# A change to a kernel

A Trainium2 kernel in raw Bass. Each change is traced through the code before it is run; then its result is given, and at the end why.

## The inputs

From the reference program:

~~~python
kernel_name = 'mk_seq_postln_d2_jaxref_r8_0048f4'
~~~

The reference program's inputs, by name, type and shape:

~~~text
L0_attn_x: float32 [2, 1024, 128]
L0_attn_w_q: float32 [128, 1024]
L0_attn_w_kv: float32 [128, 2048]
L0_attn_w_out: float32 [1024, 128]
L0_attn_b_out: float32 [128]
L0_attn_scale: float32 [1, 16, 1, 1]
L0_ffn_gate_w: float32 [8, 128]
L0_ffn_wg: float32 [8, 512, 128]
L0_ffn_wu: float32 [8, 512, 128]
L0_ffn_wd: float32 [8, 128, 512]
L1_attn_a_log: float32 [128, 16]
L1_attn_b: float32 [128, 16]
L1_attn_c: float32 [128, 16]
L1_attn_dt_w: float32 [128, 128]
L1_attn_dt_b: float32 [128]
L1_attn_conv_w: float32 [128, 1, 3]
L1_attn_conv_b: float32 [128]
L1_ffn_router_w: float32 [8, 128]
L1_ffn_w_fc: float32 [8, 512, 128]
L1_ffn_w_proj: float32 [8, 128, 512]
L1_ffn_shared_fc: float32 [512, 128]
L1_ffn_shared_proj: float32 [128, 512]
~~~

## The kernel

This version passes the check below. Parts that the changes do not touch are left out, as marked.

~~~python
import concourse.bass as bass
from concourse import mybir
from contextlib import ExitStack
F32 = mybir.dt.float32
F16 = mybir.dt.float16
BF16 = mybir.dt.bfloat16
U32 = mybir.dt.uint32
ALU = mybir.AluOpType
ACT = mybir.ActivationFunctionType
AX = mybir.AxisListType.X
P = 128
B, S, D = 2, 1024, 128
# ... lines 13 to 16 left out
E = 8
FF = 512
NC = FF // P
DS = 16
# ... lines 21 to 23 left out
def wait(eng, sem, count):
    if not isinstance(count, int) or count > 0:
        eng.wait_ge(sem, count)
# ... lines 27 to 57 left out
def before(place, s, n=PJ):
# ... lines 59 to 79 left out
class Constants:
    def __init__(self, nc, t, io, sb, sem):
        self.t, self.io = t, io
# ... lines 83 to 88 stand in the diff
        t, io = self.t, self.io
        loads = ((self.al[:, :], "a_log"), (self.bb[:, :], "b"), (self.cc[:, :], "c"), (t["dtw"][:, :], "dtwT"),
                 (t["dtb"][:, :], "dt_b"), (t["cvw"][:, :], "conv_w"), (t["cvb"][:, :], "conv_b"),
                 (t["gate"][:, :], "gateT"), (t["router"][:, :], "routerT"))
        for dst, name in loads:
# ... lines 94 to 119 stand in the diff
        eng.wait_ge(self.s_loaded, 16 * 9)
        eng.tensor_scalar(self.na[:, :], self.al[:, :], -1.0, None, ALU.mult).then_inc(s_sum, 1)
        eng.scalar_tensor_tensor(out=t["bc"][:, :], in0=self.bb[:, :], scalar=DT_RANGE / 2, in1=self.cc[:, :], op0=ALU.mult,
                                 op1=ALU.mult).then_inc(s_sum, 1)
# ... lines 124 to 127 left out
        eng.tensor_tensor(self.na[:, :], self.mxa[:, :], self.ln[:, :], ALU.add).then_inc(s_sum, 1)
        eng.wait_ge(s_sum, 5)
        eng.tensor_scalar(t["A_step"][:, :], self.na[:, :], -DT_RANGE / 2, None, ALU.mult).then_inc(s_sum, 1)
        eng.tensor_scalar(t["A_least"][:, :], self.na[:, :], -DT_MIN - DT_RANGE / 2, None, ALU.mult).then_inc(s_sum, 1)
        eng.tensor_scalar(t["dtb_half"][:, :], t["dtb"][:, :], 0.5, None, ALU.mult).then_inc(s_sum, 1)
# ... lines 133 to 137 left out
def attention(nc, io, t):
    es = ExitStack()
    sem = Semaphores(nc, "at")
    def sb(name, shape, dt):
        return es.enter_context(nc.sbuf_tensor(name, shape, dt))
    def ps(name, shape, dt):
        return es.enter_context(nc.psum_tensor(name, shape, dt))
    with es:
# ... lines 146 to 177 left out
        s_loaded = {k: sem("s_ld_" + k) for k in ("x", "wo", "scl")}
# ... lines 179 to 219 left out
        constants = Constants(nc, t, io, sb, sem)
        block = es.enter_context(nc.Block())
        def heads(eng, emit, constants=None):
# ... lines 223 to 246 left out
        def _(eng):
            for c in range(WCH):
                eng.dma_start(w_f32[:, chunk(c)], io["wqkv"][:, chunk(c)]).then_inc(s_w_loaded[c], 16)
                if c == 0:
                    for m in range(2):
                        cs = slice(S * m, S * m + S)
                        eng.dma_start(xT_f32[:, cs], io["xT"][:, cs]).then_inc(s_x_loaded[m], 16)
                    eng.dma_start(scl[:, :], io["scale"].partition_broadcast(P)).then_inc(s_loaded["scl"], 16)
            eng.dma_start(wo[:, :], io["wout"]).then_inc(s_loaded["wo"], 16)
            eng.dma_start(t["x"][:, :, :], io["x"].rearrange("(t p) d -> p t d", p=P)).then_inc(s_loaded["x"], 16)
            eng.dma_start(bout[:, :], io["b_out"].partition_broadcast(P)).then_inc(s_loaded["x"], 16)
            constants.sync(eng)
            def load(i):
                wait(eng, s_up_low, 2 * i)
# ... lines 261 to 266 stand in the diff
            def m0_free(h, j, i, s, here=0):
                wait(eng, s_squares, 8 * h + j)
# ... lines 269 to 310 left out
            def av(i, s):
# ... lines 312 to 321 left out
                for kt in range(KT):
                    tile = bat * 8 + kh * KT + kt
                    for r in range(2):
# ... lines 325 to 327 left out
                        first = kh == 0 and kt == 0 and r == 0
# ... lines 329 to 387 left out
            eng.wait_ge(s_loaded["wo"], 16)
# ... lines 389 to 391 left out
        def _(eng):
            def read_proj(h, hb, j):
                J, G, g, b = 8 * h + j, 4 * h + j // 2, j // 2, j // 2 % 2
                r = 2 * (j % 2)
                wait(eng, s_projected, J + 1)
# ... lines 397 to 418 left out
            def exps(i, s):
# ... lines 420 to 424 left out
                eng.activation(Pr[:, n % PB, :, :], SC[s % 2][:, :, :], ACT.Exp,
                               bias=cur_nesc[:, b:b + 1],
                               scale=cur_esc[:, b:b + 1]).then_inc(s_exps, 1)
# ... lines 428 to 468 left out
        def _(eng):
# ... lines 470 to 511 left out
            def start_residual():
                eng.wait_ge(s_loaded["x"], 32)
                eng.tensor_tensor(t["x"][:, :, :], t["x"][:, :, :],
                                  bout[:, :].unsqueeze(1).to_broadcast([P, NT, D]), ALU.add).then_inc(s_residual, 1)
            def read_out(i, s):
# ... lines 517 to 523 left out
                eng.tensor_tensor(Ob[:, 2 * u:2 * u + 2, DH * b:DH * b + DH], o[:, :, 0:DH],
                                  rden[:, u % 4, :].unsqueeze(2).to_broadcast([P, 2, DH]), ALU.mult).then_inc(
                                      s_outputs, 1)
            def add_out(i, u):
                wait(eng, s_out_product, 8 * i + u + 1)
                acc = t["x"][:, 2 * u:2 * u + 2, :]
                eng.tensor_tensor(acc, acc, out_bank(i, u).rearrange("p (r c) -> p r c", r=2),
                                  ALU.add).then_inc(s_out_added, 1)
            def head_scale(b, h):
                wait(eng, s_exps, SLOTS * (h - 1))
                eng.tensor_copy(cur_esc[:, b:b + 1], esc[:, bass.ds(h, 1)]).then_inc(s_head_scale, 1)
                eng.tensor_scalar(cur_nesc[:, b:b + 1], esc[:, bass.ds(h, 1)], -1.0, None, ALU.mult).then_inc(
# ... lines 536 to 593 left out
        def _(eng):
# ... lines 595 to 601 left out
            def inverse_norms(h, hb, g):
# ... lines 603 to 605 left out
                eng.tensor_tensor(rn[:, b, :, :], ss2[:, b, :, :],
                                  half[:, 0:1].unsqueeze(2).to_broadcast([P, 4, 2]), ALU.pow).then_inc(s_inverse_norms, 1)
# ... lines 608 to 637 left out
            for m in (t["ident16"], t["ident32"]):
                eng.affine_select(out=m[:, :], in_=m[:, :], compare_op=ALU.not_equal, fill=1.0, base=0,
                                  pattern=[[-1, P]], channel_multiplier=1).then_inc(s_ident, 1)
# ... lines 641 to 648 left out
            heads(eng, slot, constants.gpsimd)
    sem.end()
# ... lines 651 to 661 stand in the diff
SHARED_0 = 2 * TILES
SPARSE_2 = SHARED_0 + TB
SHARED_1 = SPARSE_2 + TILES
# ... lines 665 to 674 stand in the diff
def sorted_tile(u):
    for phase, first in enumerate(SORTED_FIRST):
        if first <= u < first + TILES:
            return phase, u - first
    return None
def sorted_before(u):
    return sum(sorted_tile(v) is not None for v in range(u))
def shared_tile(u):
    for b, first in enumerate((SHARED_0, SHARED_1)):
# ... lines 684 to 687 left out
    return sum(shared_tile(v) is not None for v in range(u))
# ... lines 689 to 691 left out
def chunk_tiles(c):
    return slice(CHUNK * c, min(CHUNK * c + CHUNK, TILES))
def mixtures(nc, io, t, out):
    es = ExitStack()
    sem = Semaphores(nc, "mx")
    with es:
        def sb(name, shape, dt):
            return es.enter_context(nc.sbuf_tensor(name, shape, dt))
        x, xs, ys = t["x"], t["xs"], t["ys"]
        xT = sb("xT", [P, T], F32)
        xl = sb("xl", [P, T], F16)
        w1h = [sb(f"w1h{c}", [P, (E + 1) * P], F16) for c in range(NC)]
        w1l = [sb(f"w1l{c}", [P, (E + 1) * P], F16) for c in range(NC)]
# ... lines 705 to 712 stand in the diff
        yb = sb("yb", [P, YR, D], F32)
        yg = sb("yg", [P, 2, TB, D], F32)
        scratch = sb("scratch", [P, 3 + NEA, S], F32)
# ... lines 716 to 718 left out
        st = sb("st", [P, HR, S], F32)
        diag = sb("diag", [P, DS, P], F32)
# ... lines 721 to 724 left out
        ix = sb("ix", [P, B, TB, 8], U32)
        ixf = sb("ixf", [P, B, 2, TB], F32)
        df, ex, e1 = (sb(n, [P, B, TB], F32) for n in ("df", "ex", "e1"))
        pk = sb("pk", [P, B, 2, TB], F32)
        hot = sb("hot", [P, 2, TB, E], F32)
        over = sb("over", [P, E, E], F32)
        tiles, cum, base = (sb(n, [P, E], F32) for n in ("tiles", "cum", "base"))
        pos = sb("pos", [P, TB, E], F32)
# ... lines 733 to 740 stand in the diff
        YB = [es.enter_context(nc.psum_tensor(f"YB{i}", [P, 512], F32)) for i in range(2)]
        DB = es.enter_context(nc.psum_tensor("DB", [P, 512], F32))
# ... lines 743 to 745 left out
        (s_stats, s_mv, s_ve, s_rstd, s_nmr, s_rows, s_turned, s_xT, s_xl, s_state_added) = (
            sem(n) for n in ("stats", "mv", "ve", "rstd", "nmr", "rows", "turned", "xT", "xl", "state_added"))
        (s_logits, s_largest, s_differences, s_indices, s_index_values, s_one_hot, s_mask, s_exp, s_denominator,
         s_first_weight, s_second_weight, s_ranks, s_over, s_tile_counts, s_tile_ends, s_bases, s_positions,
         s_products, s_slot_values, s_slots, s_past, s_owners, s_weight_offsets) = (
            sem(n) for n in ("logits", "largest", "differences", "indices", "index_values", "one_hot", "mask", "exp",
                             "denominator", "first_weight", "second_weight", "ranks", "over", "tile_counts",
                             "tile_ends", "bases", "positions", "products", "slot_values", "slots", "past", "owners",
                             "weight_offsets"))
# ... lines 755 to 760 stand in the diff
         s_down_products, s_down_read, s_shared_added, s_combined, s_out) = (
            sem(n) for n in ("sorted_turned", "sorted_read", "gate_products", "up_products", "activated", "hidden",
                             "squared", "down_products", "down_read", "shared_added", "combined", "out"))
        (s_convolved, s_step_products, s_sigmoids, s_step_inputs, s_decays, s_states, s_state_products) = (
            sem(n) for n in ("convolved", "step_products", "sigmoids", "step_inputs", "decays", "states",
                             "state_products"))
        block = es.enter_context(nc.Block())
        def turn_bank(l, b, h):
            return (UB if l == 2 else YB)[h]
        def route_bank(ph):
            return (DB, XB, UB[0], UB[0])[ph]
        @block.sync
        def _(eng):
            def load(ph, c):
                J = TILES * ph
# ... lines 776 to 787 stand in the diff
                for h in range(2):
                    eng.wait_ge(s_rows, TB * n + 4 * h + 4)
                    at = TB * b + 4 * h
                    eng.dma_start(rows[:, 4 * h:4 * h + 4, :], x[:, at:at + 4, :]).then_inc(s_out, 16)
            eng.dma_start(stage, io["up1"]).then_inc(s_w1_loaded, 16)
# ... lines 793 to 823 stand in the diff
                    elif l == 2:
                        eng.wait_ge(s_hidden, 2 * TILES)
                        eng.wait_ge(s_positions, b + 2)
                        eng.wait_ge(s_over, b + 2)
                    elif n:
                        eng.wait_ge(s_xT, 2 * (n - 1) + h + 1)
                    for r in range(4):
                        mm = eng.transpose(turn_bank(l, b, h)[:, P * r:P * r + P], x[:, TB * b + 4 * h + r, :],
                                           t["ident32"][:, :])
                    mm.then_inc(s_turned, 1)
# ... lines 834 to 851 left out
            def sorted_turn(u):
                ph, j = sorted_tile(u)
                J = TILES * ph + j
                if j % CHUNK == 0:
                    eng.wait_ge(s_sorted_loaded[j // CHUNK], 16 * ph + 16)
# ... lines 857 to 859 left out
                wait(eng, s_sorted_read, J)
# ... lines 861 to 874 left out
            def up_products(u):
# ... lines 876 to 889 left out
                if l == 0:
                    wait(eng, s_hidden, u - 1)
                else:
                    wait(eng, s_activated, u - 1)
# ... lines 894 to 901 left out
                mm.then_inc(s_gate_products, 1)
# ... lines 903 to 909 left out
            def down_products(u):
# ... lines 911 to 914 left out
                if l == 0:
                    if u + LAG2 >= 2 * TILES:
                        eng.wait_ge(s_hidden, u + 1)
                else:
                    wait(eng, s_squared, u + 1 - 2 * TILES)
                if u == SHARED_0:
                    eng.wait_ge(s_wd1_loaded, 16 * NC)
                wait(eng, s_down_read, sorted_before(u))
# ... lines 923 to 928 left out
            def step_products(b):
                eng.wait_ge(s_convolved, 3 * b + 3)
                eng.wait_ge(s_xT, 2 * norm_number(1, b) + 2)
                for h in range(2):
                    eng.matmul(turn_bank(1, b, h)[:, :], t["dtw"][:, :], xf[:, 512 * h:512 * h + 512], start=True,
                               stop=True).then_inc(s_step_products, 1)
            def state_products(b, n):
                N = DS * b + n
                if n == 0:
                    eng.wait_ge(s_sigmoids, 2 * b + 2)
                    wait(eng, s_state_added, 2 * b)
                    eng.wait_ge(s_diag, DS)
                eng.wait_ge(s_states, N + 1)
                for k in range(TB):
                    mm = eng.matmul(YB[k // 4][:, P * (k % 4):P * (k % 4) + P], st[:, N % HR, P * k:P * k + P],
                                    diag[:, n, :], start=n == 0 and k % 4 == 0, stop=n == DS - 1 and k % 4 == 3,
                                    skip_group_check=True)
                mm.then_inc(s_state_products, 1)
# ... lines 947 to 955 left out
            for u in range(SHARED_0 + LAG2):
                if u + 1 < SHARED_0:
                    sorted_turn(u + 1)
                if u < SHARED_0:
# ... lines 960 to 969 stand in the diff
            turn(1, 1)
            ranks(2)
            for u in range(SHARED_0, SPARSE_2 + LAG2):
                if u < SPARSE_2:
                    up_products(u)
                if u >= SHARED_0 + LAG2:
# ... lines 976 to 985 left out
            for u in range(SPARSE_2, UNITS + LAG2):
# ... lines 987 to 992 left out
                for n in states_behind(u):
                    state_products(1, n)
                if u == TURN_2:
                    turn(2, 1)
                    logits(3)
                if u == TURN_2 + 2:
# ... lines 999 to 1014 stand in the diff
            def split_high(ph):
                l, b = ph // 2, ph % 2
                eng.wait_ge(s_rows, TB * norm_number(2 * l, b) + TB)
                eng.activation(split[:, b, :, 0:D], x[:, TB * b:TB * b + TB, :], ACT.Copy).then_inc(s_split_high, 1)
# ... lines 1019 to 1027 left out
            def sorted_read(u):
                J = sorted_before(u)
                eng.wait_ge(s_sorted_turned, J + 1)
                wait(eng, s_gate_products, u - 2)
                wait(eng, s_up_products, min(u - 2, 2 * TILES))
                eng.activation(xgT[:, u % HR, :, :].rearrange("p m s -> p (m s)"), XB[:, :].bitcast(F16)[:, 0:2 * P],
                               ACT.Copy).then_inc(s_sorted_read, 1)
            def activate(u):
# ... lines 1036 to 1042 stand in the diff
                wait(eng, s_down_products, u - HR + 1)
                eng.activation(hid[:, u % HR, :], act[:, u % 2, :], ACT.Square).then_inc(s_squared, 1)
            def down_read(u):
                J = sorted_before(u)
                eng.wait_ge(s_down_products, u + 1)
                wait(eng, s_y_stored[J % YR], 16 * (J // YR))
                eng.activation(yb[:, J % YR, :], DB[:, 0:D], ACT.Copy).then_inc(s_down_read, 1)
            def sigmoids(b):
                wait(eng, s_decays, DS * b)
                for h in range(2):
                    eng.wait_ge(s_step_products, 2 * b + h + 1)
                    eng.activation(sg[:, 512 * h:512 * h + 512], turn_bank(1, b, h)[:, :], ACT.Tanh,
                                   bias=t["dtb_half"][:, 0:1], scale=0.5).then_inc(s_sigmoids, 1)
            def decays(b, n):
                N = DS * b + n
                eng.wait_ge(s_sigmoids, 2 * b + 2)
                wait(eng, s_states, N - NEA + 1)
                eng.activation(ea[:, N % NEA, :], sg, ACT.Exp, bias=t["A_least"][:, n:n + 1],
                               scale=t["A_step"][:, n:n + 1]).then_inc(s_decays, 1)
# ... lines 1062 to 1070 left out
            for u in range(SHARED_0 + LAG2):
                if u + 1 < SHARED_0:
                    sorted_read(u + 1)
                if u < SHARED_0:
                    activate(u)
                if u >= LAG2:
# ... lines 1077 to 1088 stand in the diff
            rows(1, 1)
            read(1, 1)
            split_high(2)
            weights(2)
            for u in range(SHARED_0, SPARSE_2):
                activate(u)
                if u == STEP_1:
                    sigmoids(1)
# ... lines 1097 to 1121 left out
        def _(eng):
            def statistics(l, b, halves=range(2)):
                n = norm_number(l, b)
                for h in halves:
                    ks = range(4 * h, 4 * h + 4)
                    for k in ks:
                        if l in (1, 3):
                            eng.wait_ge(s_combined, 2 * TB * (l - 1 + b) + TB * h + 4 + k % 4 + 1)
# ... lines 1130 to 1136 left out
                    eng.tensor_scalar(ve[:, b, 4 * h:4 * h + 4], mv[:, b, 4 * h:4 * h + 4, 1], EPS, None,
                                      ALU.add).then_inc(s_ve, 1)
            def shifts(l, b, halves=range(2)):
                n = norm_number(l, b)
                for h in halves:
                    hs = slice(4 * h, 4 * h + 4)
                    eng.wait_ge(s_rstd, 2 * n + h + 1)
                    eng.scalar_tensor_tensor(out=nmr[:, b, hs], in0=mv[:, b, hs, 0], scalar=-1.0, in1=rstd[:, b, hs],
                                             op0=ALU.mult, op1=ALU.mult).then_inc(s_nmr, 1)
            def split_low(ph):
                b = ph % 2
                eng.wait_ge(s_split_high, ph + 1)
                eng.tensor_tensor(split[:, b, :, D:2 * D], x[:, TB * b:TB * b + TB, :], split[:, b, :, 0:D],
                                  ALU.subtract).then_inc(s_split_low, 1)
            def choose(ph):
# ... lines 1152 to 1159 left out
                    eng.max_index(ix[:, b, k, :], mx[:, b, k, :], lg[:, k, :]).then_inc(s_indices, 1)
                eng.wait_ge(s_indices, TB * ph + TB)
# ... lines 1162 to 1167 stand in the diff
                                  ALU.is_equal).then_inc(s_one_hot, 1)
                eng.wait_ge(s_one_hot, ph + 1)
                eng.tensor_tensor(t["mask"][:, b, 0:TB * E].rearrange("p (k e) -> p k e", e=E), hot[:, 0, :, :],
                                  hot[:, 1, :, :], ALU.add).then_inc(s_mask, 1)
            def probabilities(ph):
                b = ph % 2
                eng.wait_ge(s_exp, ph + 1)
                eng.tensor_scalar(e1[:, b, :], ex[:, b, :], 1.0, None, ALU.add).then_inc(s_denominator, 1)
# ... lines 1176 to 1178 left out
                eng.tensor_tensor(pk[:, b, 1, :], ex[:, b, :], pk[:, b, 0, :], ALU.mult).then_inc(s_second_weight, 1)
            def place(ph):
# ... lines 1181 to 1185 left out
                eng.tensor_tensor(over[:, :, :], count.unsqueeze(2).to_broadcast([P, E, E]),
                                  t["starts"][:, :].unsqueeze(1).to_broadcast([P, E, E]), ALU.is_gt).then_inc(s_over, 1)
                eng.wait_ge(s_over, ph + 1)
                eng.tensor_reduce(tiles[:, :], over[:, :, :], AX, ALU.add).then_inc(s_tile_counts, 1)
                eng.wait_ge(s_tile_counts, ph + 1)
                eng.tensor_tensor_scan(cum[:, :], t["ones"][:, :], tiles[:, :], 0.0, ALU.mult,
                                       ALU.add).then_inc(s_tile_ends, 1)
                eng.wait_ge(s_tile_ends, ph + 1)
                eng.tensor_tensor(base[:, :], cum[:, :], tiles[:, :], ALU.subtract).then_inc(s_bases, 1)
                eng.wait_ge(s_bases, ph + 1)
                eng.scalar_tensor_tensor(out=pos[:, :, :], in0=base[:, :].unsqueeze(1).to_broadcast([P, TB, E]),
                                         scalar=float(P), in1=rank, op0=ALU.mult, op1=ALU.add).then_inc(s_positions, 1)
                eng.wait_ge(s_positions, ph + 1)
                eng.tensor_tensor(prod[:, :, :, :], hot[:, :, :, :],
                                  pos[:, :, :].unsqueeze(1).to_broadcast([P, 2, TB, E]), ALU.mult).then_inc(
                                      s_products, 1)
                eng.wait_ge(s_products, ph + 1)
# ... lines 1203 to 1215 stand in the diff
                eng.wait_ge(s_w1_high, m + 1)
# ... lines 1217 to 1222 stand in the diff
            def hidden(u):
# ... lines 1224 to 1230 stand in the diff
                xk = x[:, TB * b + k, :]
# ... lines 1232 to 1238 stand in the diff
                    for i in range(4 * h, 4 * h + 4):
                        if k:
                            eng.wait_ge(s_combined, 2 * TB * ph + TB * h + i % 4 + 1)
                        xi = x[:, TB * b + i, :]
                        eng.scalar_tensor_tensor(out=xi, in0=yg[:, k, i, :], scalar=pk[:, b, k, i:i + 1], in1=xi,
                                                 op0=ALU.mult, op1=ALU.add).then_inc(s_combined, 1)
# ... lines 1245 to 1248 left out
            def add_states(b):
                wait(eng, s_state_products, DS * b + DS)
                for h in range(2):
                    at = TB * b + 4 * h
                    eng.tensor_tensor(x[:, at:at + 4, :], x[:, at:at + 4, :],
                                      YB[h][:, :].rearrange("p (r c) -> p r c", r=4), ALU.add).then_inc(
# ... lines 1255 to 1260 left out
            def convolve(b):
                xs = xT[:, b * S:b * S + S]
                eng.wait_ge(s_xT, 2 * norm_number(1, b) + 2)
                eng.tensor_scalar(xf, xs, t["cvw"][:, 1:2], t["cvb"][:, 0:1], ALU.mult, ALU.add).then_inc(
                    s_convolved, 1)
                eng.wait_ge(s_convolved, 3 * b + 1)
                eng.scalar_tensor_tensor(out=xf[:, 1:S], in0=xs[:, 0:S - 1], scalar=t["cvw"][:, 0:1], in1=xf[:, 1:S],
                                         op0=ALU.mult, op1=ALU.add).then_inc(s_convolved, 1)
                eng.wait_ge(s_convolved, 3 * b + 2)
                eng.scalar_tensor_tensor(out=xf[:, 0:S - 1], in0=xs[:, 1:S], scalar=t["cvw"][:, 2:3],
                                         in1=xf[:, 0:S - 1], op0=ALU.mult, op1=ALU.add).then_inc(s_convolved, 1)
            def step_inputs(b):
                eng.wait_ge(s_sigmoids, 2 * b + 2)
                eng.wait_ge(s_convolved, 3 * b + 3)
                wait(eng, s_states, DS * b)
                eng.scalar_tensor_tensor(out=us, in0=sg, scalar=1.0 + 2.0 * DT_MIN / DT_RANGE, in1=xf, op0=ALU.add,
                                         op1=ALU.mult).then_inc(s_step_inputs, 1)
            def scan(b, n):
                N = DS * b + n
                eng.wait_ge(s_step_inputs, b + 1)
                eng.wait_ge(s_decays, N + 1)
                wait(eng, s_state_products, N - HR + 1)
                eng.tensor_tensor_scan(st[:, N % HR, :], ea[:, N % NEA, :], us, 0.0, ALU.mult, ALU.add).then_inc(
                    s_states, 1)
# ... lines 1285 to 1296 left out
            for u in range(SHARED_0):
                hidden(u)
                if u < 2 * NC:
                    w1_low(u)
# ... lines 1301 to 1317 stand in the diff
            combine(1, 0)
            statistics(1, 1, (0,))
# ... lines 1320 to 1328 left out
            convolve(1)
            add_shared(SHARED_0)
            add_shared(SHARED_0 + 1)
            step_inputs(1)
            for n in range(DS):
# ... lines 1334 to 1339 stand in the diff
            choose(3)
            split_low(3)
            probabilities(3)
            place(3)
# ... lines 1344 to 1349 stand in the diff
            shifts(3, 1)
        @block.gpsimd
        def _(eng):
            def inverse_deviations(l, b):
                n = norm_number(l, b)
                for h in range(2):
                    hs = slice(4 * h, 4 * h + 4)
# ... lines 1357 to 1401 stand in the diff
    ctx = ExitStack()
    with ctx:
        def sb(name, shape, dt):
            return ctx.enter_context(nc.sbuf_tensor(name, shape, dt))
        t = {
            "x": sb("x", [P, NT, D], F32),
            "ident16": sb("ident16", [P, P], F16),
            "ident32": sb("ident32", [P, P], F32),
# ... lines 1410 to 1415 stand in the diff
            "iota": sb("iota", [P, TILES], F32),
            "starts": sb("starts", [P, E], F32),
            "w0h": [sb(f"w0h{c}", [P, E * P], F16) for c in range(2 * NC)],
            "w0l": [sb(f"w0l{c}", [P, E * P], F16) for c in range(2 * NC)],
# ... lines 1420 to 1422 left out
            "dtw": sb("dtw", [P, D], F32),
            "dtb": sb("dtb", [P, 1], F32),
            "dtb_half": sb("dtb_half", [P, 1], F32),
            "cvw": sb("cvw", [P, 3], F32),
            "cvb": sb("cvb", [P, 1], F32),
# ... lines 1428 to 1435 stand in the diff
def layout(inputs):
    import numpy as np
    a = {k: np.asarray(v) for k, v in inputs.items()}
    x = a["L0_attn_x"].reshape(T, D)
    wq = a["L0_attn_w_q"].reshape(D, H, DH)
    wkv = a["L0_attn_w_kv"].reshape(D, 2, H, DH)
    def up(w):
        return w.reshape(-1, NC, P, D).transpose(3, 1, 0, 2).reshape(D, -1)
# ... lines 1444 to 1469 left out
def kernel(**inputs):
# ... lines 1471 to 1475 left out
    io = {k[3:]: nc.dram_tensor(k, a.shape, mybir.dt.from_np(a.dtype), kind="ExternalInput").ap()
# ... lines 1477 to 1480 left out
~~~

## The check

Each version is built for the chip and then run in the instruction-level simulator with its race detector on. The run must end, and the outputs must be finite and agree with the reference within bounds. A version can fail by a data race, a semaphore race, a deadlock, NaN or inf, wrong values, a read of memory that it has not written, or a refusal by the build. The simulator fills memory that was never written with NaN and refuses most reads of bytes that still belong to an earlier tile.

## Change 1, to the kernel above

~~~diff
--- before.py
+++ after.py
@@ -83,6 +83,8 @@
         self.al, self.ab, self.na, self.en, self.ln, self.mxa, self.bb, self.cc = (
             sb("c_" + n, [P, DS], F32) for n in ("al", "ab", "na", "en", "ln", "mxa", "bb", "cc"))
         self.int_iota = sb("int_iota", [P, TILES], mybir.dt.int32)
+        self.int_pad = sb("int_pad", [P, TILES], mybir.dt.int32)
+        self.int_token = sb("int_token", [P, TB], mybir.dt.int32)
         self.s_loaded, self.s_down, self.s_zero, self.s_cleared, self.s_made, self.s_sum, self.s_exp = (
             sem(n) for n in ("c_loaded", "c_down", "c_zero", "c_cleared", "c_made", "c_sum", "c_exp"))
     def sync(self, eng):
@@ -94,26 +96,36 @@
             eng.dma_start(dst, io[name]).then_inc(self.s_loaded, 16)
         for c in range(NC):
             eng.dma_start(t["wd0"][c][:, :], io["wd0"][:, E * P * c:E * P * c + E * P]).then_inc(self.s_down, 16)
-        eng.wait_ge(self.s_zero, 1)
-        for b in range(B):
-            eng.dma_start(t["xs"][b].rearrange("(j p) c -> p j c", p=P),
+        eng.wait_ge(self.s_zero, 4)
+        for rows in t["xs"]:
+            rows = rows.rearrange("(j p) c -> p j c", p=P)
+            eng.dma_start(rows[:, :, 0:2 * D],
                           t["zero"][:, :].unsqueeze(1).to_broadcast([P, TILES, 2 * D])).then_inc(self.s_cleared, 16)
-        eng.wait_ge(self.s_loaded, 16 * len(loads))
+            eng.dma_start(rows[:, :, 2 * D:ROW], t["pad"][:, :, :].bitcast(F16)).then_inc(self.s_cleared, 16)
+    def sync_ended(self, eng):
+        eng.wait_ge(self.s_loaded, 16 * 9)
         eng.wait_ge(self.s_down, 16 * NC)
-        eng.wait_ge(self.s_cleared, 16 * B)
+        eng.wait_ge(self.s_cleared, 16 * 2 * len(self.t["xs"]))
     def clear(self, eng):
-        eng.memset(self.t["zero"][:, :], 0.0).then_inc(self.s_zero, 1)
+        t = self.t
+        eng.memset(t["zero"][:, :], 0.0).then_inc(self.s_zero, 1)
+        eng.iota(self.int_pad[:, :], pattern=[[P, TILES]], base=2 * S, channel_multiplier=1).then_inc(self.s_zero, 1)
+        eng.memset(t["pad"][:, :, 1], -1.0).then_inc(self.s_zero, 1)
+        eng.wait_ge(self.s_zero, 3)
+        eng.tensor_copy(t["pad"][:, :, 0], self.int_pad[:, :]).then_inc(self.s_zero, 1)
     def gpsimd(self, eng):
         t = self.t
         eng.iota(self.int_iota[:, :], pattern=[[1, TILES]], base=0, channel_multiplier=0).then_inc(self.s_made, 1)
         eng.memset(t["ones16"][:, :], 1.0).then_inc(self.s_made, 1)
         eng.memset(t["ones"][:, :], 1.0).then_inc(self.s_made, 1)
         eng.memset(t["mask"][:, :, :], 0.0).then_inc(self.s_made, 1)
-        eng.wait_ge(self.s_made, 4)
+        eng.iota(self.int_token[:, :], pattern=[[P, TB]], base=S, channel_multiplier=1).then_inc(self.s_made, 1)
+        eng.wait_ge(self.s_made, 5)
         eng.tensor_copy(t["iota"][:, :], self.int_iota[:, :]).then_inc(self.s_made, 1)
+        eng.tensor_copy(t["token"][:, :], self.int_token[:, :]).then_inc(self.s_made, 1)
         eng.affine_select(out=t["tri16"][:, :], in_=t["ones16"][:, :], compare_op=ALU.is_gt, fill=0.0, base=0,
                           pattern=[[1, P]], channel_multiplier=-1).then_inc(self.s_made, 1)
-        eng.wait_ge(self.s_made, 5)
+        eng.wait_ge(self.s_made, 7)
         eng.tensor_scalar(t["starts"][:, :], t["iota"][:, 0:E], float(P), None, ALU.mult).then_inc(self.s_made, 1)
     def vector(self, eng):
         t, s_sum = self.t, self.s_sum
@@ -261,6 +273,7 @@
                 eng.dma_start(wst[:, :], io["up0"][:, bass.ds(2 * FF * i, 2 * FF)]).then_inc(s_up_loaded, 16)
             for i in range(H // 2):
                 load(i)
+            constants.sync_ended(eng)
         @block.tensor
         def _(eng):
             ident16, ident32 = t["ident16"], t["ident32"]
@@ -651,11 +664,17 @@
 TB = NT // B
 TILES = 23
 SORTED = TILES * P
+ROW = 2 * D + 4
 LAG2 = 2
 CHUNK = 6
 CHUNKS = 4
+FREE_1 = 7
+NORM_3 = 10
+FREE_3 = TILES - 2
+RETURN_2_AT = (9, 10, 11, 12)
+RETURN_AT = (1, 5, 11, 17)
 HR = 3
-YR = 8
+YR = 12
 NEA = 4
 DT_MIN = 0.001
 DT_RANGE = 0.1 - 0.001
@@ -665,10 +684,22 @@
 SPARSE_3 = SHARED_1 + TB
 UNITS = SPARSE_3 + TILES
 SORTED_FIRST = (0, TILES, SPARSE_2, SPARSE_3)
-TURN_1 = SHARED_0 - 2
+TURN_1 = 33
+CONVOLVE_0 = TURN_1 + 1
+STEP_0 = TURN_1 + 3
+TANH_0 = STEP_0 + 1
+SCAN_0 = TANH_0 + 1
 STEP_1 = SHARED_0 + 3
 AHEAD = 10
 TURN_2 = SPARSE_2 + 5
+def scans_beside(u):
+    return range(u - SCAN_0, u - SCAN_0 + 1) if u >= SCAN_0 else ()
+def states_beside(u):
+    return range(u - SCAN_0 - 3, u - SCAN_0 - 2) if u >= SCAN_0 + 3 else ()
+def decays_beside(u):
+    if u == TANH_0:
+        return range(0, 2)
+    return range(u - TANH_0 + 1, u - TANH_0 + 2) if u > TANH_0 else ()
 def states_behind(u):
     n = AHEAD + 2 * (u - SPARSE_2)
     return range(n, n + 2) if AHEAD <= n < DS else ()
@@ -705,8 +736,10 @@
         wd1 = [sb(f"wd1{c}", [P, (E + 1) * P], F32) for c in range(NC)]
         up = ((t["w0h"], t["w0l"]), (w1h, w1l))
         wd = (t["wd0"], wd1)
-        split = sb("split", [P, B, TB, 2 * D], F16)
-        xg = sb("xg", [P, TILES, 2 * D], F16)
+        split = sb("split", [P, B, TB, ROW], F16)
+        address = split[:, :, :, 2 * D:ROW].bitcast(F32)
+        xg = sb("xg", [P, TILES, ROW], F16)
+        sender = xg[:, :, 2 * D:ROW].bitcast(F32)
         xgT = sb("xgT", [P, HR, 2, P], F16)
         act = sb("act", [P, 2, FF], F32)
         hid = sb("hid", [P, HR, FF], F32)
@@ -733,8 +766,10 @@
         prod = sb("prod", [P, 2, TB, E], F32)
         slot_values = sb("slot_values", [P, 2, TB], F32)
         slots = sb("slots", [P, B, 2, TB], U32)
-        past = sb("past", [1, TILES, E], F32)
-        owner = sb("owner", [1, TILES], F32)
+        past = sb("past", [P, TILES, E], F32)
+        owner = sb("owner", [P, B, TILES], F32)
+        is_first = sb("is_first", [P, TILES], F32)
+        dest = sb("dest", [P, B, TILES], U32)
         at_w = sb("at_w", [1, B, TILES], mybir.dt.int32)
         AB = [es.enter_context(nc.psum_tensor(f"AB{i}", [P, 512], F32)) for i in range(2)]
         UB = [es.enter_context(nc.psum_tensor(f"UB{i}", [P, 512], F32)) for i in range(2)]
@@ -755,6 +790,8 @@
         s_split_high, s_split_low = sem("split_high"), sem("split_low")
         s_scattered = [sem(f"scattered{i}") for i in range(4)]
         s_gathered = [[sem(f"gathered{i}_{h}") for h in range(2)] for i in range(4)]
+        s_tokens, s_first_choices, s_is_first, s_dest, s_gated = (
+            sem(n) for n in ("tokens", "first_choices", "is_first", "dest", "gated"))
         s_sorted_loaded = [sem(f"sorted_loaded{c}") for c in range(CHUNKS)]
         s_y_stored = [sem(f"y_stored{r}") for r in range(YR)]
         (s_sorted_turned, s_sorted_read, s_gate_products, s_up_products, s_activated, s_hidden, s_squared,
@@ -776,12 +813,17 @@
                 js = chunk_tiles(c)
                 eng.wait_ge(s_scattered[ph], 16 * 2 * TB)
                 wait(eng, s_sorted_turned, J - TILES + js.stop)
-                rows = xs[ph % 2].rearrange("(j p) c -> p j c", p=P)
+                wait(eng, s_dest, CHUNKS * (ph - 1) + c + 1)
+                rows = xs[ph].rearrange("(j p) c -> p j c", p=P)
                 eng.dma_start(xg[:, js, :], rows[:, js, :]).then_inc(s_sorted_loaded[c], 16)
-            def store(ph, j):
-                J = TILES * ph + j
-                eng.wait_ge(s_down_read, J + 1)
-                eng.dma_start(ys[ph % 2][P * j:P * j + P, :], yb[:, J % YR, :]).then_inc(s_y_stored[J % YR], 16)
+            def load_rows(ph, h):
+                for r in range(YR):
+                    wait(eng, s_y_stored[r], 16 * len(range(r, TILES * ph + TILES, YR)))
+                wait(eng, s_combined, 2 * TB * ph)
+                rows = ys[ph][0:2 * S].rearrange("(k i p) d -> p k i d", k=2, p=P)
+                for k in range(2):
+                    eng.dma_start(yg[:, k, 4 * h:4 * h + 4, :], rows[:, k, 4 * h:4 * h + 4, :]).then_inc(
+                        s_gathered[ph][h], 16)
             def store_out(b):
                 n = norm_number(3, b)
                 rows = out[b].rearrange("(t p) d -> p t d", p=P)
@@ -793,31 +835,22 @@
             for c in range(NC):
                 cs = slice((E + 1) * P * c, (E + 1) * P * c + (E + 1) * P)
                 eng.dma_start(wd1[c][:, :], io["wd1"][:, cs]).then_inc(s_wd1_loaded, 16)
-            for c in range(CHUNKS):
-                load(0, c)
-            for j in range(TILES):
-                store(0, j)
-                if j in (14, 17, 20):
-                    load(1, (j - 14) // 3)
-            load(1, 3)
-            for j in range(TILES):
-                store(1, j)
-            for c in range(CHUNKS):
-                load(2, c)
-            for j in range(TILES):
-                store(2, j)
-            for c in range(CHUNKS):
-                load(3, c)
-            for j in range(TILES):
-                store(3, j)
+            for ph in range(4):
+                for c in range(CHUNKS):
+                    load(ph, c)
+                if ph:
+                    load_rows(ph - 1, 0)
+                    load_rows(ph - 1, 1)
+            load_rows(3, 0)
+            load_rows(3, 1)
             for b in range(B):
                 store_out(b)
             eng.wait_ge(s_out, 16 * 2 * B)
         @block.tensor
         def _(eng):
-            def turn(l, b):
+            def turn(l, b, halves=range(2)):
                 n = norm_number(l, b)
-                for h in range(2):
+                for h in halves:
                     eng.wait_ge(s_rows, TB * n + 4 * h + 4)
                     if (l, b) == (1, 1):
                         eng.wait_ge(s_state_added, h + 1)
@@ -960,10 +993,14 @@
                     up_products(u)
                 if u >= LAG2:
                     down_products(u - LAG2)
-                if u == TURN_1:
-                    turn(1, 0)
-            step_products(0)
-            for n in range(DS):
+                if u in (TURN_1, TURN_1 + 1):
+                    turn(1, 0, (u - TURN_1,))
+                if u == STEP_0:
+                    step_products(0)
+                if u < SHARED_0:
+                    for n in states_beside(u):
+                        state_products(0, n)
+            for n in range(SHARED_0 - SCAN_0 - 3, DS):
                 state_products(0, n)
             turn(2, 0)
             logits(2)
@@ -999,16 +1036,16 @@
                     ranks(3)
         @block.scalar
         def _(eng):
-            def rows(l, b):
+            def rows(l, b, halves=range(2)):
                 n = norm_number(l, b)
-                for k in range(TB):
+                for k in range(4 * halves[0], 4 * halves[-1] + 4):
                     eng.wait_ge(s_nmr, 2 * n + k // 4 + 1)
                     xk = x[:, TB * b + k, :]
                     eng.activation(xk, xk, ACT.Identity, bias=nmr[:, b, k:k + 1], scale=rstd[:, b, k:k + 1]).then_inc(
                         s_rows, 1)
-            def read(l, b):
+            def read(l, b, halves=range(2)):
                 n = norm_number(l, b)
-                for h in range(2):
+                for h in halves:
                     eng.wait_ge(s_turned, 2 * n + h + 1)
                     at = b * S + 512 * h
                     eng.activation(xT[:, at:at + 512], turn_bank(l, b, h)[:, :], ACT.Copy).then_inc(s_xT, 1)
@@ -1036,7 +1073,10 @@
                 eng.wait_ge(s_gate_products, u + 1)
                 if u < 2 * TILES:
                     wait(eng, s_hidden, u - 1)
-                    eng.activation(act[:, u % 2, :], AB[u % 2][:, :], ACT.Silu).then_inc(s_activated, 1)
+                    if u < TANH_0:
+                        eng.activation(act[:, u % 2, :], AB[u % 2][:, :], ACT.Silu).then_inc(s_activated, 1)
+                    else:
+                        eng.activation(act[:, u % 2, :], AB[u % 2][:, :], ACT.Tanh, scale=0.5).then_inc(s_activated, 1)
                     return
                 eng.activation(act[:, u % 2, :], AB[u % 2][:, :], ACT.Relu).then_inc(s_activated, 1)
                 eng.wait_ge(s_activated, u + 1)
@@ -1077,12 +1117,16 @@
                     down_read(u - LAG2)
                 if u < 2 * NC:
                     w1_high(u)
-                if u == TURN_1 - 2:
-                    rows(1, 0)
-                if u == TURN_1:
-                    read(1, 0)
-            sigmoids(0)
-            for n in range(DS):
+                if u in (TURN_1 - 1, TURN_1):
+                    rows(1, 0, (u - TURN_1 + 1,))
+                if u in (TURN_1, TURN_1 + 1):
+                    read(1, 0, (u - TURN_1,))
+                if u == TANH_0 - 1:
+                    sigmoids(0)
+                if u < SHARED_0:
+                    for n in decays_beside(u):
+                        decays(0, n)
+            for n in range(SHARED_0 - TANH_0 + 1, DS):
                 decays(0, n)
             rows(2, 0)
             read(2, 0)
@@ -1162,6 +1206,7 @@
                 eng.tensor_copy(ixf[:, b, :, :], ix[:, b, :, 0:2].rearrange("p t k -> p k t")).then_inc(
                     s_index_values, 1)
                 eng.wait_ge(s_index_values, ph + 1)
+                eng.tensor_copy(address[:, b, :, 1], ixf[:, b, 0, :]).then_inc(s_first_choices, 1)
                 iota = t["iota"][:, 0:E].unsqueeze(1).unsqueeze(1).to_broadcast([P, 2, TB, E])
                 eng.tensor_tensor(hot[:, :, :, :], iota,
                                   ixf[:, b, :, :].unsqueeze(3).to_broadcast([P, 2, TB, E]),
@@ -1203,13 +1248,13 @@
                 eng.tensor_reduce(slot_values[:, :, :], prod[:, :, :, :], AX, ALU.add).then_inc(s_slot_values, 1)
                 eng.wait_ge(s_slot_values, ph + 1)
                 eng.tensor_copy(slots[:, b, :, :], slot_values[:, :, :]).then_inc(s_slots, 1)
-                eng.tensor_tensor(past[:, :, :], cum[0:1, :].unsqueeze(1).to_broadcast([1, TILES, E]),
-                                  t["iota"][0:1, 0:TILES].unsqueeze(2).to_broadcast([1, TILES, E]),
+                eng.tensor_tensor(past[:, :, :], cum[:, :].unsqueeze(1).to_broadcast([P, TILES, E]),
+                                  t["iota"][:, 0:TILES].unsqueeze(2).to_broadcast([P, TILES, E]),
                                   ALU.is_le).then_inc(s_past, 1)
                 eng.wait_ge(s_past, ph + 1)
-                eng.tensor_reduce(owner[:, :], past[:, :, :], AX, ALU.add).then_inc(s_owners, 1)
+                eng.tensor_reduce(owner[:, b, :], past[:, :, :], AX, ALU.add).then_inc(s_owners, 1)
                 eng.wait_ge(s_owners, ph + 1)
-                eng.tensor_scalar(at_w[:, b, :], owner[:, :], float(E - 1), float(P), ALU.min,
+                eng.tensor_scalar(at_w[:, b, :], owner[0:1, b, :], float(E - 1), float(P), ALU.min,
                                   ALU.mult).then_inc(s_weight_offsets, 1)
             def w1_low(m):
                 n = (E + 1) * P // 2
@@ -1217,6 +1262,16 @@
                 half = slice(n * (m % 2), n * (m % 2) + n)
                 eng.tensor_tensor(w1l[m // 2][:, half], stage[:, n * m:n * m + n], w1h[m // 2][:, half],
                                   ALU.subtract).then_inc(s_w1_low, 1)
+            def return_addresses(ph, c):
+                b, js = ph % 2, chunk_tiles(c)
+                eng.wait_ge(s_sorted_loaded[c], 16 * ph + 16)
+                eng.tensor_tensor(is_first[:, js], sender[:, js, 1], owner[:, b, js], ALU.is_equal).then_inc(
+                    s_is_first, 1)
+                eng.wait_ge(s_is_first, CHUNKS * ph + c + 1)
+                wait(eng, s_y_stored[(TILES * (ph - 1) - 1) % YR],
+                     16 * len(range((TILES * (ph - 1) - 1) % YR, TILES * (ph - 1), YR)) if ph > 1 else 0)
+                eng.scalar_tensor_tensor(out=dest[:, b, js], in0=is_first[:, js], scalar=-float(S),
+                                         in1=sender[:, js, 0], op0=ALU.mult, op1=ALU.add).then_inc(s_dest, 1)
             def diagonal(n):
                 eng.tensor_scalar(diag[:, n, :], t["ident32"][:, :], t["bc"][:, n:n + 1], None, ALU.mult).then_inc(
                     s_diag, 1)
@@ -1224,7 +1279,15 @@
                 eng.wait_ge(s_activated, u + 1)
                 eng.wait_ge(s_up_products, u + 1)
                 wait(eng, s_down_products, u - HR + 1)
-                eng.tensor_tensor(hid[:, u % HR, :], act[:, u % 2, :], UB[u % 2][:, :], ALU.mult).then_inc(s_hidden, 1)
+                h = hid[:, u % HR, :]
+                if u < TANH_0:
+                    eng.tensor_tensor(h, act[:, u % 2, :], UB[u % 2][:, :], ALU.mult).then_inc(s_hidden, 1)
+                    return
+                eng.scalar_tensor_tensor(out=h, in0=act[:, u % 2, :], scalar=1.0, in1=AB[u % 2][:, :], op0=ALU.add,
+                                         op1=ALU.mult).then_inc(s_gated, 1)
+                eng.wait_ge(s_gated, u - TANH_0 + 1)
+                eng.scalar_tensor_tensor(out=h, in0=h, scalar=0.5, in1=UB[u % 2][:, :], op0=ALU.mult,
+                                         op1=ALU.mult).then_inc(s_hidden, 1)
             def add_shared(u):
                 b, k = shared_tile(u)
                 eng.wait_ge(s_down_products, u + 1)
@@ -1232,7 +1295,7 @@
                 eng.tensor_tensor(xk, xk, DB[:, 0:D], ALU.add).then_inc(s_shared_added, 1)
             def combine(ph, h):
                 b = ph % 2
-                eng.wait_ge(s_gathered[ph][h], 16 * TB)
+                eng.wait_ge(s_gathered[ph][h], 32)
                 if ph > 1:
                     eng.wait_ge(s_shared_added, TB * b + TB)
                 for k in range(2):
@@ -1301,17 +1364,23 @@
                 elif u < 2 * NC + DS // 2:
                     diagonal(2 * (u - 2 * NC))
                     diagonal(2 * (u - 2 * NC) + 1)
-                if u == 33:
+                if u % TILES in RETURN_AT:
+                    return_addresses(u // TILES, RETURN_AT.index(u % TILES))
+                if u == TURN_1 - 5:
                     combine(0, 0)
                     statistics(1, 0, (0,))
-                if u == 40:
+                if u == TURN_1 - 3:
                     combine(0, 1)
                     statistics(1, 0, (1,))
-                if u == 41:
+                if u == TURN_1 - 2:
                     shifts(1, 0)
-            convolve(0)
-            step_inputs(0)
-            for n in range(DS):
+                if u == CONVOLVE_0:
+                    convolve(0)
+                if u == TANH_0:
+                    step_inputs(0)
+                for n in scans_beside(u):
+                    scan(0, n)
+            for n in range(SHARED_0 - SCAN_0, DS):
                 scan(0, n)
             add_states(0)
             statistics(2, 0)
@@ -1334,6 +1403,8 @@
                 scan(1, n)
                 if n < TB - 2:
                     add_shared(SHARED_0 + 2 + n)
+                if n in RETURN_2_AT:
+                    return_addresses(2, RETURN_2_AT.index(n))
             add_states(1)
             statistics(2, 1)
             shifts(2, 1)
@@ -1344,6 +1415,8 @@
             low(1)
             for u in range(TB):
                 add_shared(SHARED_1 + u)
+            for c in range(CHUNKS):
+                return_addresses(3, c)
             finish(2)
             shifts(3, 0)
             finish(3)
@@ -1357,45 +1430,52 @@
                     eng.wait_ge(s_ve, 2 * n + h + 1)
                     eng.tensor_tensor(rstd[:, b, hs], ve[:, b, hs], t["half"][:, 0:1].to_broadcast([P, 4]),
                                       ALU.pow).then_inc(s_rstd, 1)
-            def scatter(ph, first=None):
+            def scatter(ph, pieces=range(2 * TB)):
                 b = ph % 2
-                eng.wait_ge(s_slots, ph + 1)
-                eng.wait_ge(s_split_low, ph + 1)
-                for k in range(2):
-                    for i in range(TB):
-                        if first is not None:
-                            wait(eng, s_gate_products, first + TB * k + i)
-                        eng.indirect_dma_start(
-                            out=xs[b], out_offset=bass.IndirectOffsetOnAxis(ap=slots[:, b, k, i:i + 1], axis=0),
-                            in_=split[:, b, i, :], in_offset=None).then_inc(s_scattered[ph], 16)
-            def gather(ph, first=None):
-                b = ph % 2
-                for r in range(YR):
-                    wait(eng, s_y_stored[r], 16 * len(range(r, TILES * ph + TILES, YR)))
-                wait(eng, s_combined, 2 * TB * ph)
-                for m in range(2 * TB):
-                    h, k, i = m // TB, m % TB // 4, m // TB * 4 + m % 4
-                    if first is not None:
-                        wait(eng, s_gate_products, first + m)
+                for m in pieces:
+                    k, i = m // TB, m % TB
+                    if m == 0:
+                        eng.wait_ge(s_slots, ph + 1)
+                        eng.wait_ge(s_split_low, ph + 1)
+                        eng.wait_ge(s_first_choices, ph + 1)
+                        eng.wait_ge(s_tokens, B)
                     eng.indirect_dma_start(
-                        out=yg[:, k, i, :], out_offset=None, in_=ys[b],
-                        in_offset=bass.IndirectOffsetOnAxis(ap=slots[:, b, k, i:i + 1], axis=0)).then_inc(
-                            s_gathered[ph][h], 16)
+                        out=xs[ph], out_offset=bass.IndirectOffsetOnAxis(ap=slots[:, b, k, i:i + 1], axis=0),
+                        in_=split[:, b, i, :], in_offset=None).then_inc(s_scattered[ph], 16)
+            def give_back(ph, j):
+                J = TILES * ph + j
+                eng.wait_ge(s_dest, CHUNKS * ph + j // CHUNK + 1)
+                eng.wait_ge(s_down_read, J + 1)
+                eng.indirect_dma_start(
+                    out=ys[ph], out_offset=bass.IndirectOffsetOnAxis(ap=dest[:, ph % 2, j:j + 1], axis=0),
+                    in_=yb[:, J % YR, :], in_offset=None).then_inc(s_y_stored[J % YR], 16)
+            for b in range(B):
+                eng.tensor_copy(address[:, b, :, 0], t["token"][:, :]).then_inc(s_tokens, 1)
             inverse_deviations(0, 0)
             inverse_deviations(0, 1)
             scatter(0)
-            scatter(1, -3)
-            gather(0, 25)
-            inverse_deviations(1, 0)
-            gather(1)
+            scatter(1, range(FREE_1))
+            for j in range(TILES):
+                give_back(0, j)
+                if FREE_1 + j < 2 * TB:
+                    scatter(1, (FREE_1 + j,))
+            for j in range(TILES):
+                give_back(1, j)
+                if j == 5:
+                    inverse_deviations(1, 0)
             inverse_deviations(2, 0)
             inverse_deviations(1, 1)
             scatter(2)
-            inverse_deviations(2, 1)
-            scatter(3, 64)
-            gather(2, SPARSE_3 + 1)
-            inverse_deviations(3, 0)
-            gather(3)
+            for j in range(TILES):
+                give_back(2, j)
+                if j == NORM_3:
+                    inverse_deviations(2, 1)
+                if j >= FREE_3:
+                    scatter(3, range(8 * (j - FREE_3), 8 * (j - FREE_3) + 8))
+            for j in range(TILES):
+                give_back(3, j)
+                if j == 6:
+                    inverse_deviations(3, 0)
             inverse_deviations(3, 1)
     sem.end()
 def program(nc, io, out):
@@ -1410,6 +1490,8 @@
             "tri16": sb("tri16", [P, P], F16),
             "ones16": sb("ones16", [P, P], F16),
             "zero": sb("zero", [P, 2 * D], F16),
+            "pad": sb("pad", [P, TILES, 2], F32),
+            "token": sb("token", [P, TB], F32),
             "mask": sb("mask", [P, B, (TB + 1) * E], F16),
             "half": sb("half", [P, 1], F32),
             "ones": sb("ones", [P, E], F32),
@@ -1428,8 +1510,8 @@
             "A_step": sb("A_step", [P, DS], F32),
             "A_least": sb("A_least", [P, DS], F32),
             "bc": sb("bc", [P, DS], F32),
-            "xs": [nc.dram_tensor(f"xs{b}", (SORTED, 2 * D), F16).ap() for b in range(B)],
-            "ys": [nc.dram_tensor(f"ys{b}", (SORTED, D), F32).ap() for b in range(B)],
+            "xs": [nc.dram_tensor(f"xs{ph}", (SORTED, ROW), F16).ap() for ph in range(2 * B)],
+            "ys": [nc.dram_tensor(f"ys{ph}", (2 * S + SORTED, D), F32).ap() for ph in range(2 * B)],
         }
         attention(nc, io, t)
         mixtures(nc, io, t, out)
~~~

### Trace

1. The hunks, in order.
 - Constants: `int_pad`, `int_token`; `xs` cleared in two pieces per buffer; final waits move to `sync_ended`; `s_zero` target 4, `s_made` targets 5 and 7.
 - Attention sync queue: `sync_ended` after the loads.
 - Parameters: ROW=260, YR 8→12, TURN_1=33, STEP_0=36, TANH_0=37, SCAN_0=38, and the helpers `scans_beside`, `states_beside`, `decays_beside`.
 - Buffers: `split` and `xg` get 4 more F16 columns, viewed as F32 (`address`, `sender`); `past`, `owner`, `is_first`, `dest`; five new semaphores.
 - Sync: `store` goes, `load_rows` comes, and the main order is rewritten.
 - Tensor and scalar: layer 1 of batch 0 is spread over units 33 to 45; Tanh replaces Silu from unit 37.
 - Vector: `return_addresses`, a two-step `hidden`, and `combine` waiting for 32.
 - GpSimd: `give_back` (indirect store) replaces `gather`; the order is new.
 - Program: `pad`, `token`, four `xs`, four `ys` of 2S+SORTED rows.

2. Constants. `s_zero` gets zero, iota and memset (3), then the copy into `pad` (4); sync waits for 4, so `zero` and `pad` are written before the clearing DMAs. Clearing gives 2·4·16 = 128, and `sync_ended` waits for `16 * 2 * len(xs)` = 128. There are 9 loads, matching `16 * 9`. `s_made` reaches 5, then the two copies make 7, before `starts` reads `iota`. The call of `clear` is in left-out lines, so its engine is not visible.

3. Addresses. Is each destination in range and unique? `token` = 1024+128i+p, and a first choice subtracts 1024: rows 0..1023 or 1024..2047. Pad = 2048+128j+p, at most 2048+2816+127 = 4991, and `ys` has 2048+2944 = 4992 rows. Pad expert is -1, never equal to `owner`, so nothing is subtracted. The rows written in one `give_back` are distinct, which meets the Trainium skill's DMA rule that scatter indices must be unique. The F32 views start at byte 512 of a 520-byte row, a multiple of 4. Closed.

4. Space. The large printed tiles come to about 202,000 B when `wd0` is taken as F32, against about 208 KiB. The printed small ones add several KiB, but some tiles are left out, so the total cannot be formed. Growth is about 3 KiB, mostly `yb` (4·512 B). No refusal can be shown.

5. `dest` is double-buffered by `ph % 2`. For ph = 2 the wait is on slot 22 % 12 = 10, value 32, which covers only J = 22. Could an earlier give-back still be reading `dest`? By then the vector queue must have passed `combine(0, h)`, whose loads were issued after sync had waited on all 12 `s_y_stored` values. Ordered by that.

6. Phase 0 to 1. Sync: `load(0, 0..3)`, then `load(1, 0..3)`, then `load_rows(0, 0)` and `load_rows(0, 1)`. `load(1, 3)` needs `s_scattered[1]` = 256, `s_sorted_turned` ≥ 23, `s_dest` ≥ 4. The last scatter piece, m = 15, follows `give_back(0, 8)`; the addresses come at vector units 1, 5, 11, 17. `load_rows(0, ..)` needs give-back 22, whose `down_read(22)` falls at scalar unit 24. `combine(0, 0)` is at vector unit 28. All producers come earlier; it runs.

7. Layer 1 of batch 0. Vector `shifts(1, 0)` at unit 31 needs `inverse_deviations(1, 0)`, after `give_back(1, 5)`: J = 28, `down_read` at scalar unit 30. Scalar `rows` at 32 and 33, PE `turn` at 33 and 34, scalar `read` at 33 and 34, vector `convolve` at 34, PE `step_products` at 36, `sigmoids(0)` at scalar 36, decays from 37, scans from 38, state products from 41. Each consumer has its producer in the same or an earlier unit. Tails: decays 10..15, scans 8..15, states 5..15, consistent with the helper ranges over u < 46.

8. `hidden` from unit 37: h = (tanh(a/2)+1)·a, then ·0.5·UB = silu(a)·UB. The second instruction waits for `s_gated` u-36. Each instruction has one PSUM input, AB then UB, within the VectorE limit of one PSUM tensor input. PE rewrites AB only after `wait(eng, s_hidden, u - 1)`. Closed.

9. Phase 1 to 2. Does the sync order hold here as well? With `ph` = 2 the loop issues `load(2, 0)` first, and `load_rows(1, 0)` only after all four loads:
 `for c in range(CHUNKS): load(ph, c)` then `if ph: load_rows(ph - 1, 0)`.
 `load(2, 0)` starts with `eng.wait_ge(s_scattered[ph], 16 * 2 * TB)`, that is `s_scattered[2]` ≥ 256. Only `scatter(2)` on GpSimd raises it.

10. GpSimd reaches `scatter(2)` through `inverse_deviations(2, 0)`, `inverse_deviations(1, 1)`, `scatter(2)`. The middle one has `eng.wait_ge(s_ve, 2 * n + h + 1)` for the norm of layer 1, batch 1. That value comes from vector `statistics(1, 1, ..)`, which for l = 1 waits `s_combined` ≥ 2·8·(1-1+1)+8h+4+k%4+1, at least 21 at h = 0. `combine(0, ..)` gives 2·2·4 = 16 in total; the rest must come from `combine(1, ..)`.

11. `combine(1, 0)` starts with `eng.wait_ge(s_gathered[ph][h], 32)`. The only increments of `s_gathered[1][0]` are the two DMAs of `load_rows(1, 0)`, 16 each, and they stand on sync behind `load(2, 0)`. The circle: sync waits for `scatter(2)`; GpSimd waits for statistics of (1, 1); vector waits in `combine(1, 0)` for `load_rows(1, 0)`; that is behind the sync wait.

12. Can a left-out line break it? `norm_number` is left out, but (1, 1) is fifth in the vector's order, after (0,0), (0,1), (1,0), (2,0), so its `s_ve` count cannot arrive earlier in a working kernel. Independently, `scatter(2)` also waits `s_slots` ≥ 3, from `place(2)`. That needs layer-2 rows, hence `shifts(2, 0)` after `statistics(2, 0)`; and `combine(1, 0)` follows `statistics(2, 0)` directly in the vector queue, so `place(2)` is after it. The second path closes the same circle. The earlier version avoided this: `gather(1)` was issued by GpSimd ahead of `scatter(2)`, and sync's `load(2, c)` held up nothing that `combine(1, ..)` needed.

13. Remaining places. Phase 3: `load_rows(2, ..)` stands behind `load(3, ..)`, which needs `scatter(3)`, issued after `give_back(2, 21)` and `place(3)`; vector runs `place(3)` before `finish(2)`, so no similar circle shows there. `load_rows(3, ..)` has no load ahead of it that waits on its result.

14. Weighing. Address arithmetic, clearing, the Tanh form and the interleaved scan hold on the printed lines. The circle of step 11 is met on every schedule, since it consists only of queue order and waits with a single producer each. Forecast: sync, GpSimd and vector stop around the start of phase 2, a deadlock.

Verdict before the run: it deadlocks (chance of passing: 3 in 100).

### Result

The version deadlocked.

~~~text
DeadlockException: Deadlock detected!
simulate(): machine quiescent with 31 timeline(s) still parked — deadlock:
  core 0 I-17402: parked on SemWait { wait: SyncWait { sync_type: semaphore, id: 142, ant_name: Some("scattered2_mx"), wait_mode: sem_ge_imm, wait_value: Some(256), wait_reg: None }, receive_overhead_ns: 0 }
  core 0 I-21410: parked on SemWait { wait: SyncWait { sync_type: semaphore, id: 110, ant_name: Some("rows_mx"), wait_mode: sem_ge_imm, wait_value: Some(28), wait_reg: None }, receive_overhead_ns: 12 }
  core 0 I-25017: parked on SemWait { wait: SyncWait { sync_type: semaphore, id: 109, ant_name: Some("nmr_mx"), wait_mode: sem_ge_imm, wait_value: Some(7), wait_reg: None }, receive_overhead_ns: 8 }
[cut]
~~~

## Trying a fix

Steps 9 to 12 found this circle: `scattered2_mx` at 256 is sync's wait in `load(2, 0)`. `rows_mx` at 28 = 8·3+4 and `nmr_mx` at 7 = 2·3+1 fit norm 3, likely (2, 0). The rest is cut. Beyond the trace, `inverse_deviations(2, 1)` behind `give_back(2, 10)` closes a second circle.

~~~diff
--- before.py
+++ after.py
@@ -670,5 +670,4 @@
 CHUNKS = 4
 FREE_1 = 7
-NORM_3 = 10
 FREE_3 = TILES - 2
 RETURN_2_AT = (9, 10, 11, 12)
@@ -837,7 +836,10 @@
                 eng.dma_start(wd1[c][:, :], io["wd1"][:, cs]).then_inc(s_wd1_loaded, 16)
             for ph in range(4):
+                if ph == 2:
+                    load_rows(1, 0)
+                    load_rows(1, 1)
                 for c in range(CHUNKS):
                     load(ph, c)
-                if ph:
+                if ph % 2:
                     load_rows(ph - 1, 0)
                     load_rows(ph - 1, 1)
@@ -1467,8 +1469,7 @@
             inverse_deviations(1, 1)
             scatter(2)
+            inverse_deviations(2, 1)
             for j in range(TILES):
                 give_back(2, j)
-                if j == NORM_3:
-                    inverse_deviations(2, 1)
                 if j >= FREE_3:
                     scatter(3, range(8 * (j - FREE_3), 8 * (j - FREE_3) + 8))
~~~

`load_rows(1, ..)` now needs only phase 1 give-backs and `combine(0, ..)`, so `combine(1, 0)` can run. `give_back(2, 10)` needs unit 64, which PE multiplies at loop unit 66, after `turn(2, 1)` at 59; the moved call needs states finished at unit 56, and the ring of 12 absorbs the delay. No count or space changes. The risk lies in left-out vector and scalar lines, and in values or races of phases 2 and 3 not yet reached. Chance of passing: 77 in 100.

The patched version passed the check.

The run confirms that both changes together suffice; neither was run alone, and the patched version was not run on a chip. The patch cures the fault. It gives up placing the norm step among the phase 2 stores, so these now follow `inverse_deviations(2, 1)`. The forecast's "needs only phase 1 give-backs" is short: `range(r, TILES * ph + TILES, YR)` starts at r, so phase 0's are counted too.

## Why change 1 failed

Each queue runs in order, and a wait holds everything behind it; both circles come from work placed behind a wait whose producer needs that work. The waits and the order of calls are in the code. Before the change, GpSimd issued `gather(1)` ahead of `scatter(2)`, and `inverse_deviations(2, 1)` right after it, while phase 2 stores stood on sync. A chip would hang too.

The trace in hindsight. Steps 9 to 11 decided it. Step 12's reading of the order, (2, 0) before (1, 1), fits the values in the message.

Step 13 is false in "no similar circle shows there": with `NORM_3 = 10`, GpSimd cannot pass `give_back(2, 10)` before `s_down_read` reaches 57, while PE stands at `turn(2, 1)`, unit 59, before unit 64 is done. No run showed this circle by itself.

Step 5 is false in "covers only J = 22": slot 10 at value 32 counts J = 10 and J = 22; its ordering through `combine(0, h)` still holds.

Step 8 is too wide in "PE rewrites AB only after `wait(eng, s_hidden, u - 1)`": units 46 and 47 are past layer 0 and take the other branch, `wait(eng, s_activated, u - 1)`, which does not cover the new reads of AB in `hidden(44)` and `hidden(45)`. `turn(2, 0)`, ahead of them in the PE queue, waits for `s_hidden` at `2 * TILES` and covers those reads.

Step 4 could not form the space total; the build reached the simulator, so space did not refuse it. Step 2 left open the engine for `clear`, which rests on left-out lines. Step 1's "units 33 to 45" starts one unit late: scalar `rows(1, 0, ..)` begins at `TURN_1 - 1` = 32, as step 7 has it.

To carry over. When work moves within or between in-order queues, list for each blocking wait everything queued behind it, and check that its producer needs none of that. Do this for every engine-position constant as well, such as where a norm step sits among stores.
